# Hand-scheduled raw-engine kernel for a pre-norm SSM mixer layer followed by a ternary-weight FFN, over 16 blocks of 512 tokens

A Trainium2 kernel in raw Bass, reviewed for correctness before it was run.

## The reference

~~~python
import numpy as np
import jax
import jax.numpy as jnp
def _softmax(x, axis=-1):
    return jax.nn.softmax(x, axis=axis)
def _gelu(x):
    return jax.nn.gelu(x, approximate=True)
def _silu(x):
    return jax.nn.silu(x)
def _sigmoid(x):
    return jax.nn.sigmoid(x)
def _layernorm(x, axis=-1, eps=1e-05):
    m = jnp.mean(x, axis=axis, keepdims=True)
    v = jnp.var(x, axis=axis, keepdims=True)
    return (x - m) / jnp.sqrt(v + eps)
def _scatter_add(tgt, idx, src, axis=0):
    return tgt.at[idx].add(src)
def _segment_sum(src, seg, n):
    return jax.ops.segment_sum(src, seg, n)
kernel_name = 'mk_seq_preln_d1_jaxref_r4_333e51'
def setup_inputs(seed: int=0):
    np.random.seed(seed)
    _w = jnp.asarray
    def _L0_attn_setup():
        import jax, jax.numpy as jnp
        import numpy as np
        D_MODEL, D_STATE, D_CONV, EXPAND, NHEADS, NGROUPS = (256, 16, 4, 2, 8, 1)
        D_INNER = D_MODEL * EXPAND
        HEADDIM = D_INNER // NHEADS
        D_XBC = D_INNER + 2 * NGROUPS * D_STATE
        D_IN_PROJ = 3 * D_INNER + D_XBC + NHEADS
        BATCH, SEQLEN = (2, 512)
        LN_EPS = 1e-05
        def _silu(x):
            return x * jax.nn.sigmoid(x)
        key = jax.random.key(seed)
        ks = jax.random.split(key, 8)
        u = jax.random.normal(ks[0], (BATCH, SEQLEN, D_MODEL), dtype=jnp.float32)
        W_in = jax.random.normal(ks[1], (D_IN_PROJ, D_MODEL), jnp.float32) / np.sqrt(D_MODEL)
        conv_w = jax.random.normal(ks[2], (D_XBC, 1, D_CONV), jnp.float32) / np.sqrt(D_CONV)
        conv_b = jnp.zeros((D_XBC,), jnp.float32)
        dt = jnp.exp(jax.random.uniform(ks[3], (NHEADS,)) * (np.log(0.1) - np.log(0.001)) + np.log(0.001))
        dt_bias = dt + jnp.log(-jnp.expm1(-dt))
        A_log = jnp.log(jax.random.uniform(ks[4], (NHEADS,), minval=0.9, maxval=0.999))
        D_param = jnp.ones((NHEADS,), jnp.float32)
        ln_gamma = jnp.ones((D_INNER,), jnp.float32)
        ln_beta = jnp.zeros((D_INNER,), jnp.float32)
        W_gate = jax.random.normal(ks[5], (D_INNER, D_INNER), jnp.float32) / np.sqrt(D_INNER)
        b_gate = jnp.zeros((D_INNER,), jnp.float32)
        W_out = jax.random.normal(ks[6], (D_MODEL, 2 * D_INNER), jnp.float32) / np.sqrt(2 * D_INNER)
        return dict(u=u, W_in=W_in, conv_w=conv_w, conv_b=conv_b, dt_bias=dt_bias, A_log=A_log, D_param=D_param, ln_gamma=ln_gamma, ln_beta=ln_beta, W_gate=W_gate, b_gate=b_gate, W_out=W_out)
    _L0_attn_in = _L0_attn_setup()
    def _L0_ffn_setup():
        import jax, jax.numpy as jnp
        import numpy as np
        EPS = 1e-06
        LN_EPS = 1e-05
        def _absmean_core(W):
            gamma = jnp.mean(jnp.abs(W)) + EPS
            Ws = W / gamma
            Wq = jnp.sign(Ws) * jnp.minimum(jnp.round(jnp.abs(Ws)), 1.0)
            return (Wq, gamma)
        @jax.custom_vjp
        def absmean(W):
            return _absmean_core(W)[0]
        def _absmean_fwd(W):
            Wq, gamma = _absmean_core(W)
            return (Wq, gamma)
        def _absmean_bwd(gamma, g):
            return (g / gamma,)
        absmean.defvjp(_absmean_fwd, _absmean_bwd)
        def layernorm(x, w, b, eps=LN_EPS):
            mu = jnp.mean(x, axis=-1, keepdims=True)
            var = jnp.mean((x - mu) ** 2, axis=-1, keepdims=True)
            return (x - mu) * jax.lax.rsqrt(var + eps) * w + b
        key = jax.random.key(seed)
        k1, k2, k3 = jax.random.split(key, 3)
        d, h = (256, 1024)
        B, T = (8, 512)
        return {'x': jax.random.normal(k1, (B, T, d), jnp.float32), 'W_fc': jax.random.normal(k2, (h, d), jnp.float32), 'ln_w': jnp.ones((h,), jnp.float32), 'ln_b': jnp.zeros((h,), jnp.float32), 'W_proj': jax.random.normal(k3, (d, h), jnp.float32)}
    _L0_ffn_in = _L0_ffn_setup()
    _d = {'L0_attn_u': _L0_attn_in['u'], 'L0_attn_W_in': _L0_attn_in['W_in'], 'L0_attn_conv_w': _L0_attn_in['conv_w'], 'L0_attn_conv_b': _L0_attn_in['conv_b'], 'L0_attn_dt_bias': _L0_attn_in['dt_bias'], 'L0_attn_A_log': _L0_attn_in['A_log'], 'L0_attn_D_param': _L0_attn_in['D_param'], 'L0_attn_ln_gamma': _L0_attn_in['ln_gamma'], 'L0_attn_ln_beta': _L0_attn_in['ln_beta'], 'L0_attn_W_gate': _L0_attn_in['W_gate'], 'L0_attn_b_gate': _L0_attn_in['b_gate'], 'L0_attn_W_out': _L0_attn_in['W_out'], 'L0_ffn_W_fc': _L0_ffn_in['W_fc'], 'L0_ffn_ln_w': _L0_ffn_in['ln_w'], 'L0_ffn_ln_b': _L0_ffn_in['ln_b'], 'L0_ffn_W_proj': _L0_ffn_in['W_proj']}
    _x0 = _d['L0_attn_u']
    _d['L0_attn_u'] = jax.random.normal(jax.random.fold_in(jax.random.key(seed), 1), (8, 1024, 256), dtype=_x0.dtype)
    del _x0
    return _d
def reference(L0_attn_u, L0_attn_W_in, L0_attn_conv_w, L0_attn_conv_b, L0_attn_dt_bias, L0_attn_A_log, L0_attn_D_param, L0_attn_ln_gamma, L0_attn_ln_beta, L0_attn_W_gate, L0_attn_b_gate, L0_attn_W_out, L0_ffn_W_fc, L0_ffn_ln_w, L0_ffn_ln_b, L0_ffn_W_proj):
    def _L0_attn_ref(u, W_in, conv_w, conv_b, dt_bias, A_log, D_param, ln_gamma, ln_beta, W_gate, b_gate, W_out):
        import jax, jax.numpy as jnp
        import numpy as np
        D_MODEL, D_STATE, D_CONV, EXPAND, NHEADS, NGROUPS = (256, 16, 4, 2, 8, 1)
        D_INNER = D_MODEL * EXPAND
        HEADDIM = D_INNER // NHEADS
        D_XBC = D_INNER + 2 * NGROUPS * D_STATE
        D_IN_PROJ = 3 * D_INNER + D_XBC + NHEADS
        BATCH, SEQLEN = (2, 512)
        LN_EPS = 1e-05
        def _silu(x):
            return x * jax.nn.sigmoid(x)
        B, L, _ = u.shape
        zxbcdt = u @ W_in.T
        z0 = zxbcdt[..., :D_INNER]
        x0 = zxbcdt[..., D_INNER:2 * D_INNER]
        xBC = zxbcdt[..., 3 * D_INNER:3 * D_INNER + D_XBC]
        dt = jax.nn.softplus(zxbcdt[..., -NHEADS:] + dt_bias)
        A = -jnp.exp(A_log)
        xBC_c = jnp.transpose(xBC, (0, 2, 1))
        xBC_c = jax.lax.conv_general_dilated(xBC_c, conv_w, window_strides=(1,), padding=[(D_CONV - 1, 0)], dimension_numbers=('NCH', 'OIH', 'NCH'), feature_group_count=D_XBC)
        xBC = _silu(jnp.transpose(xBC_c, (0, 2, 1)) + conv_b)
        x = xBC[..., :D_INNER].reshape(B, L, NHEADS, HEADDIM)
        Bm = xBC[..., D_INNER:D_INNER + D_STATE]
        Cm = xBC[..., D_INNER + D_STATE:]
        def step(h, inp):
            x_t, B_t, C_t, dt_t = inp
            dA = jnp.exp(dt_t * A)[:, :, None, None]
            h = dA * h + dt_t[:, :, None, None] * x_t[..., None] * B_t[:, None, None, :]
            y_t = jnp.einsum('bhpn,bn->bhp', h, C_t) + D_param[None, :, None] * x_t
            return (h, y_t)
        h0 = jnp.zeros((B, NHEADS, HEADDIM, D_STATE), u.dtype)
        xs = (jnp.moveaxis(x, 1, 0), jnp.moveaxis(Bm, 1, 0), jnp.moveaxis(Cm, 1, 0), jnp.moveaxis(dt, 1, 0))
        _, y = jax.lax.scan(step, h0, xs)
        y = jnp.moveaxis(y, 0, 1).reshape(B, L, D_INNER)
        mu = y.mean(-1, keepdims=True)
        var = ((y - mu) ** 2).mean(-1, keepdims=True)
        y = (y - mu) * jax.lax.rsqrt(var + LN_EPS) * ln_gamma + ln_beta
        gate = jax.nn.sigmoid(y @ W_gate.T + b_gate)
        y = gate * y
        mlp_skip = _silu(z0) * x0
        return jnp.concatenate([mlp_skip, y], axis=-1) @ W_out.T
    def _L0_ffn_ref(x, W_fc, ln_w, ln_b, W_proj):
        import jax, jax.numpy as jnp
        import numpy as np
        EPS = 1e-06
        LN_EPS = 1e-05
        def _absmean_core(W):
            gamma = jnp.mean(jnp.abs(W)) + EPS
            Ws = W / gamma
            Wq = jnp.sign(Ws) * jnp.minimum(jnp.round(jnp.abs(Ws)), 1.0)
            return (Wq, gamma)
        @jax.custom_vjp
        def absmean(W):
            return _absmean_core(W)[0]
        def _absmean_fwd(W):
            Wq, gamma = _absmean_core(W)
            return (Wq, gamma)
        def _absmean_bwd(gamma, g):
            return (g / gamma,)
        absmean.defvjp(_absmean_fwd, _absmean_bwd)
        def layernorm(x, w, b, eps=LN_EPS):
            mu = jnp.mean(x, axis=-1, keepdims=True)
            var = jnp.mean((x - mu) ** 2, axis=-1, keepdims=True)
            return (x - mu) * jax.lax.rsqrt(var + eps) * w + b
        h = jnp.einsum('btd,hd->bth', x, absmean(W_fc))
        h = jax.nn.gelu(h, approximate=False)
        h = layernorm(h, ln_w, ln_b)
        return jnp.einsum('bth,dh->btd', h, absmean(W_proj))
    x = L0_attn_u
    x = x + _L0_attn_ref(_layernorm(x, axis=-1), L0_attn_W_in, L0_attn_conv_w, L0_attn_conv_b, L0_attn_dt_bias, L0_attn_A_log, L0_attn_D_param, L0_attn_ln_gamma, L0_attn_ln_beta, L0_attn_W_gate, L0_attn_b_gate, L0_attn_W_out)
    x = x + _L0_ffn_ref(_layernorm(x, axis=-1), L0_ffn_W_fc, L0_ffn_ln_w, L0_ffn_ln_b, L0_ffn_W_proj)
    return x
_drawn_inputs = setup_inputs
def setup_inputs(seed=0):
    import zlib
    import numpy as np
    out = dict(_drawn_inputs(seed))
    spreads = {'L0_attn_conv_b': (0.0, 0.1),
     'L0_attn_D_param': (1.0, 0.2),
     'L0_attn_ln_gamma': (1.0, 0.2),
     'L0_attn_ln_beta': (0.0, 0.1),
     'L0_attn_b_gate': (0.0, 0.516),
     'L0_ffn_ln_w': (1.0, 0.2),
     'L0_ffn_ln_b': (0.0, 0.1)}
    factors = {'L0_attn_A_log': 8.0}
    for name, (base, spread) in spreads.items():
        noise = np.random.default_rng([zlib.crc32(name.encode()), seed]).standard_normal(out[name].shape)
        drawn = base * np.exp(spread * noise) if base else spread * noise
        out[name] = jnp.asarray(drawn.astype(out[name].dtype))
    for name, factor in factors.items():
        out[name] = (out[name] * factor).astype(out[name].dtype)
    return out
~~~

## The kernel

A first version; none has passed the check yet.

The kernel computes the whole layer on one core with five explicit engine queues. Build-time tokens of the form (semaphore, count) order all cross-engine traffic. Each block is split into three generators: `gen_a` (norm, projections, conv), `gen_b` (chunked scan, gate, output projection) and `gen_c` (FFN). `run` interleaves these by estimated PE time, so stages of neighbouring blocks overlap. Matmul accuracy comes from fp16 hi/lo splits, and staging buffers are aliased so that everything fits in SBUF.

~~~python
from contextlib import ExitStack
import numpy as np
import concourse.bass as bass
import concourse.mybir as mybir
from concourse.alu_op_type import AluOpType as ALU
P = 128
T = 512
NBLK = 16
NCH = 4
DM = 256
DI = 512
SW = 64.0
SMALL = {}
_at = 0
for _n, _w in (("dtb", 8), ("alog", 8), ("dcol", 4), ("lng", 4), ("lnb", 4), ("bg", 4), ("cw", 20), ("cb", 5),
               ("lnw", 8), ("lnbf", 8)):
    SMALL[_n] = (_at, _at + _w)
    _at += _w
NSMALL = _at
class Engine:
    def __init__(self, sem):
        self.sem = sem
        self.count = 0
        self.queue = []
        self.met = {}
    def wait(self, *tokens):
        for t in tokens:
            if t is None:
                continue
            if isinstance(t, list):
                self.wait(*t)
                continue
            sem, value = t
            if self.met.get(id(sem), 0) >= value:
                continue
            self.met[id(sem)] = value
            self.queue.append(lambda e, sem=sem, value=value: e.wait_ge(sem, value))
    def do(self, waits, name, *args, **kw):
        self.wait(*waits)
        self.count += 1
        sem = self.sem
        method = {
            "matmul": lambda e: e.matmul(*args, **kw), "transpose": lambda e: e.transpose(*args, **kw),
            "activation": lambda e: e.activation(*args, **kw),
            "tensor_tensor": lambda e: e.tensor_tensor(*args, **kw),
            "tensor_scalar": lambda e: e.tensor_scalar(*args, **kw),
            "scalar_tensor_tensor": lambda e: e.scalar_tensor_tensor(*args, **kw),
            "tensor_copy": lambda e: e.tensor_copy(*args, **kw), "memset": lambda e: e.memset(*args, **kw),
            "bn_stats": lambda e: e.bn_stats(*args, **kw), "bn_aggr": lambda e: e.bn_aggr(*args, **kw),
        }[name]
        self.queue.append(lambda e: method(e).then_inc(sem, 1))
        return (sem, self.count)
    def quiet(self, name, *args, **kw):
        if name == "matmul":
            self.queue.append(lambda e: e.matmul(*args, **kw))
        else:
            self.queue.append(lambda e: e.transpose(*args, **kw))
    def dma(self, waits, sem, value, out, in_):
        self.wait(*waits)
        self.queue.append(lambda e: e.dma_start(out, in_).then_inc(sem, 16))
        return (sem, value)
def build(nc, x_d, small_d, const_d, win_d, wg_d, wout_d, wfc_d, wpj_d, out_d):
    f32 = mybir.dt.float32
    f16 = mybir.dt.float16
    ACT = mybir.ActivationFunctionType
    ctx = ExitStack()
    with ctx:
        def sb(name, shape, dt=f32):
            return ctx.enter_context(nc.sbuf_tensor(name, shape, dt))
        def sem(name):
            return ctx.enter_context(nc.semaphore(name))
        PE, V, A, G, SP = (Engine(sem(n)) for n in ("s_pe", "s_dve", "s_act", "s_pool", "s_sp"))
        s_x = [sem(f"s_x{n}") for n in range(3)]
        s_o = [sem(f"s_o{n}") for n in range(2)]
        s_w = [sem(f"s_w{n}") for n in range(7)]
        small = sb("small", [P, NSMALL])
        const = sb("const", [P, 5 * P])
        ident, maskf, smask = const[:, 0:P], const[:, P:2 * P], const[:, 3 * P:4 * P]
        rep = const[0:16, 4 * P:5 * P]
        ul = sb("ul", [P, 2, P], f16)
        upto, after = ul[:, 0, :], ul[:, 1, :]
        def sm(n):
            return small[:, SMALL[n][0]:SMALL[n][1]]
        NIN = 1024 + 512 + 48 + 8
        XS0, BC0, DT0 = 1024, 1536, 1584
        win = sb("win", [P, 2, 2, NIN], f16)
        wg = sb("wg", [P, 2, 4, DI], f16)
        wout = sb("wout", [P, 2, 8, DM], f16)
        wfc = sb("wfc", [P, 2, 1024], f16)
        wpj = sb("wpj", [P, 8, DM], f16)
        r0 = sb("r0", [P, DM])
        aneg = sb("aneg", [P, 8])
        bgh = sb("bgh", [P, 4])
        cws = sb("cws", [P, 5, 4])
        gam = sb("gam", [P, 4])
        x = sb("x", [P, 3, NCH, DM])
        x2 = sb("x2", [P, 2, NCH, DM])
        xn = sb("xn", [P, NCH, DM])
        xnT = sb("xnT", [P, 2, 2, T], f16)
        x3T = sb("x3T", [P, 2, 2, T], f16)
        cat = sb("cat", [P, 2, 2, 4, T], f16)
        caty = sb("caty", [P, 2, 4, T], f16)
        xbuf = sb("xbuf", [P, 5, T + 3])
        cv = sb("cv", [P, 2, 5, T])
        ct = sb("ct", [16, T])
        sz = sb("sz", [P, 2, T])
        Xd = sb("Xd", [P, NCH, T])
        EM = sb("EM", [P, 8, P])
        rh = sb("rh", [P, 2, 8, P], f16)
        ec = sb("ec", [P, T])
        dec = sb("dec", [P, NCH])
        BE = sb("BE", [P, NCH, 8, 16])
        yT = sb("yT", [P, 4, T])
        yhl = sb("yhl", [P, 2, 4, T], f16)
        th = sb("th", [P, T])
        gy = th
        h = sb("h", [P, NCH, 1024])
        hT = sb("hT", [P, 2, 8, T], f16)
        st1 = sb("st1", [P, NCH, 6])
        mv1 = sb("mv1", [P, NCH, 2])
        rs1 = sb("rs1", [P, NCH])
        st3 = sb("st3", [P, NCH, 6])
        mv3 = sb("mv3", [P, NCH, 2])
        rs3 = sb("rs3", [P, NCH])
        sty = sb("sty", [P, NCH, 6])
        mvy = sb("mvy", [P, NCH, 2])
        rsy = sb("rsy", [P, NCH])
        sth = sb("sth", [P, NCH, 2, 6])
        mvh = sb("mvh", [P, NCH, 2])
        rsh = sb("rsh", [P, NCH])
        u = sb("u", [P, 2, NCH, 8])
        dtt = sb("dtt", [P, 6, NCH, 8])
        ahl = sb("ahl", [P, 2, NCH, 8], f16)
        arep = th[:, :].bitcast(f16).rearrange("p (q c e n) -> p q c e n", q=2, c=NCH, e=8)
        esuf = sb("esuf", [P, NCH, 8])
        Gm = sb("Gm", [P, 2, P])
        ones = Gm[:, 0, :]
        S = sb("S", [P, 3, P])
        banks = [ctx.enter_context(nc.psum_tensor(f"bank{n}", [P, T], f32)) for n in range(8)]
        free = [(b, None) for b in banks]
        def take():
            return free.pop(0)
        def give(bank, token):
            free.append((bank, token))
        dn = {}
        x_v = x_d.rearrange("b (i c p) d -> (b i) p c d", c=NCH, p=P)
        out_v = out_d.rearrange("b (i c p) d -> (b i) p c d", c=NCH, p=P)
        def load_x(i):
            return SP.dma([dn.get(("x_read", i - 3))], s_x[i % 3], 16 * (i // 3 + 1), x[:, i % 3, :, :], x_v[i])
        dn["x", 0] = load_x(0)
        tc = SP.dma([], s_w[0], 16, const[:, :], const_d)
        ts = SP.dma([], s_w[1], 16, small[:, :], small_d)
        wst = h[:, :, :].rearrange("p c f -> p (c f)")[:, 0:2 * NIN].rearrange("p (k n) -> p k n", k=2)
        for k in range(2):
            wsrc = win_d[k * P:(k + 1) * P, :]
            for n, (a, b, o) in enumerate(((0, 1024, 0), (1536, 2048, XS0), (2048, 2064, BC0), (2064, 2080, BC0 + 32),
                                           (2080, 2088, DT0))):
                tw = SP.dma([], s_w[2], 16 * (5 * k + n + 1), wst[:, k, o:o + b - a], wsrc[:, a:b])
        wgs, wos = yT[:, :, :], Xd[:, :, :].rearrange("p c t -> p (c t)").rearrange("p (k n) -> p k n", k=8)
        hTf = hT[:, :, :, :].rearrange("p a f t -> p (a f t)").bitcast(f32)
        wfs, wps = hTf[:, 0:2048], hTf[:, 2048:4096]
        twg = SP.dma([], s_w[3], 16, wgs, wg_d.rearrange("(k p) n -> p k n", p=P))
        two = SP.dma([], s_w[4], 16, wos, wout_d.rearrange("(k p) n -> p k n", p=P))
        twf = SP.dma([], s_w[5], 16, wfs.rearrange("p (k n) -> p k n", k=2), wfc_d.rearrange("(k p) n -> p k n", p=P))
        twp = SP.dma([], s_w[6], 16, wps.rearrange("p (k n) -> p k n", k=8), wpj_d.rearrange("(k p) n -> p k n", p=P))
        pad = V.do([], "memset", wst[:, :, BC0 + 16:BC0 + 32], 0.0)
        t_ones = V.do([], "memset", ones, 1.0)
        t_ul = V.do([tc], "tensor_copy", ul[:, :, :], const[:, P:3 * P].rearrange("p (a b) -> p a b", a=2))
        t_cw = V.do([ts], "tensor_scalar", cws[:, :, :], sm("cw").rearrange("p (j k) -> p j k", j=5), 1.0 / SW, None,
                    ALU.mult)
        t_bg = V.do([ts], "tensor_scalar", bgh[:, :], sm("bg"), 0.5, None, ALU.mult)
        a = A.do([tw, pad, ts, tc], "activation", win[:, 0, :, :], wst, ACT.Copy, scale=SW)
        t_win = V.do([a, tw], "scalar_tensor_tensor", win[:, 1, :, :].rearrange("p k n -> p (k n)"),
                     wst.rearrange("p k n -> p (k n)"), SW, win[:, 0, :, :].rearrange("p k n -> p (k n)"),
                     ALU.mult, ALU.subtract)
        dn["h_free"] = t_win
        a = A.do([ts], "activation", aneg[:, :], sm("alog"), ACT.Exp)
        t_an = V.do([a], "tensor_scalar", aneg[:, :], aneg[:, :], -1.0, None, ALU.mult)
        def prep_rest():
            a1 = A.do([twg], "activation", wg[:, 0, :, :], wgs, ACT.Copy, scale=SW)
            dn["wg"] = V.do([a1], "scalar_tensor_tensor", wg[:, 1, :, :].rearrange("p k n -> p (k n)"),
                            wgs.rearrange("p k n -> p (k n)"), SW, wg[:, 0, :, :].rearrange("p k n -> p (k n)"),
                            ALU.mult, ALU.subtract)
            for half, s in ((0, SW), (1, SW / 2)):
                k0 = 4 * half
                a1 = A.do([two], "activation", wout[:, 0, k0:k0 + 4, :], wos[:, k0:k0 + 4, :], ACT.Copy, scale=s)
                dn["wout"] = V.do([a1], "scalar_tensor_tensor",
                                  wout[:, 1, k0:k0 + 4, :].rearrange("p k n -> p (k n)"),
                                  wos[:, k0:k0 + 4, :].rearrange("p k n -> p (k n)"), s,
                                  wout[:, 0, k0:k0 + 4, :].rearrange("p k n -> p (k n)"), ALU.mult, ALU.subtract)
            yield 0
            habs = h[:, 0:2, :].rearrange("p c f -> p (c f)")
            hab2 = h[:, 2:4, :].rearrange("p c f -> p (c f)")
            a1 = A.do([twf, t_win], "activation", habs, wfs, ACT.Abs, accum_out=gam[:, 0:1])
            a2 = A.do([twp], "activation", hab2, wps, ACT.Abs, accum_out=gam[:, 1:2])
            b, f = take()
            m = PE.do([a1, a2, t_ones, f], "matmul", b[:, 0:2], ones, gam[:, 0:2], start=True, stop=True)
            dn["Gm_read", 0] = m
            v = V.do([m], "tensor_scalar", gam[:, 2:4], b[:, 0:2], 1.0 / 262144.0, 1e-6, ALU.mult, ALU.add)
            v = V.do([v], "tensor_scalar", gam[:, 2:4], gam[:, 2:4], 0.5, None, ALU.mult)
            v = V.do([v], "tensor_scalar", gam[:, 0:2], gam[:, 2:4], -1.0, None, ALU.mult)
            give(b, v)
            yield 0
            neg = h[:, 0:2, :].rearrange("p c f -> p (c f)")
            for n, (src, dst) in enumerate(((wfs, wfc[:, :, :].rearrange("p k n -> p (k n)")),
                                            (wps, wpj[:, :, :].rearrange("p k n -> p (k n)")))):
                below = V.do([v, a2], "tensor_scalar", neg, src, gam[:, n:n + 1], None, ALU.is_lt)
                v = V.do([below], "scalar_tensor_tensor", dst, src, gam[:, 2 + n:3 + n], neg, ALU.is_gt, ALU.subtract)
                yield 0
            dn["wq"] = v
            bhl = hT[:, :, 0:2, :].rearrange("p a f t -> p a (f t)").rearrange("p a (k m) -> p a k m", k=8)
            bsrc = sm("lnbf").unsqueeze(2).broadcast_to([P, 8, P])
            v1 = V.do([v], "tensor_copy", bhl[:, 0], bsrc)
            v2 = V.do([v1], "tensor_tensor", bhl[:, 1], bsrc, bhl[:, 0], ALU.subtract)
            b, f = take()
            PE.wait(v1, v2, f)
            for k in range(8):
                for part in range(2):
                    m = PE.do([], "matmul", b[:, 0:DM], bhl[:, part, k, :], wpj[:, k, :],
                              start=(k == 0 and part == 0), stop=(k == 7 and part == 1))
            dn["r0"] = V.do([m], "tensor_copy", r0[:, :], b[:, 0:DM])
            give(b, dn["r0"])
            dn["hT_read"] = m
            dn["h_free"] = v
            yield 0
        mhalf = sb("mhalf", [P, NCH])
        t_mh = V.do([], "memset", mhalf[:, :], -0.5)
        def rsqrt(waits, dst, var):
            v = V.do(waits, "tensor_scalar", dst, var, 1e-5, None, ALU.add)
            return G.do([v, t_mh], "tensor_tensor", dst, dst, mhalf[:, 0:dst.shape[1]], ALU.pow)
        def ln_T(src, src_t, st, mv, rs, dst, key, i):
            for c in range(NCH):
                b1 = V.do([src_t], "bn_stats", st[:, c, :], src[:, c, :])
            for c in range(NCH):
                b2 = V.do([b1], "bn_aggr", mv[:, c, :], st[:, c, :])
            r = rsqrt([b2], rs[:, :], mv[:, :, 1])
            yield 0
            n = [V.do([r, dn.get("xn_read")], "tensor_scalar", xn[:, c, :], src[:, c, :], mv[:, c, 0:1],
                      rs[:, c:c + 1], ALU.subtract, ALU.mult) for c in range(NCH)]
            dn[key, "norm", i] = n[-1]
            for k in range(2):
                b, f = take()
                PE.wait(f, tc)
                for c in range(NCH):
                    m = PE.do([n[c]], "transpose", b[:, c * P:(c + 1) * P], xn[:, c, k * P:(k + 1) * P], ident)
                a = A.do([m, dn.get((key, "read", i - 1))], "activation", dst[:, 0, k, :], b[:, :], ACT.Copy)
                v = V.do([a], "tensor_tensor", dst[:, 1, k, :], b[:, :], dst[:, 0, k, :], ALU.subtract)
                give(b, v)
                if k == 1:
                    dn["xn_read"] = m
                yield 0.44
            dn[key, i] = v
        def three(b_ap, lhs, rhs, waits, ks):
            PE.wait(*waits)
            seq = [(k, q) for k in ks for q in ((0, 0), (0, 1), (1, 0))]
            for n, (k, (p, q)) in enumerate(seq):
                if n + 1 < len(seq):
                    PE.quiet("matmul", b_ap, lhs(p, k), rhs(q, k), start=(n == 0), stop=False)
                else:
                    m = PE.do([], "matmul", b_ap, lhs(p, k), rhs(q, k), start=False, stop=True)
            return m
        def gen_a(i):
            if i + 1 < NBLK:
                dn["x", i + 1] = load_x(i + 1)
            yield from ln_T(x[:, i % 3], dn["x", i], st1, mv1, rs1, xnT, "xnT", i)
            ready = dn["xnT", i]
            def fm(col, width, b):
                return three(b[0:width, :], lambda p, k: win[:, p, k, col:col + width], lambda q, k: xnT[:, q, k, :],
                             [ready, t_win, free_t], range(2))
            b, free_t = take()
            for c in range(NCH):
                m = three(b[:, 8 * c:8 * c + 8], lambda p, k: xnT[:, p, k, c * P:(c + 1) * P],
                          lambda q, k: win[:, q, k, DT0:DT0 + 8], [ready, t_win, free_t], range(2))
            dn["u", i] = V.do([m, dn.get(("u_read", i - 2))], "scalar_tensor_tensor", u[:, i % 2, :, :],
                              b[:, 0:32].rearrange("p (c e) -> p c e", c=NCH), 1.0 / SW,
                              sm("dtb").unsqueeze(1).broadcast_to([P, NCH, 8]), ALU.mult, ALU.add)
            give(b, dn["u", i])
            yield 0.7
            if i % 2 == 0:
                halo = V.do([dn.get("halo_src")], "memset", xbuf[:, :, 0:3], 0.0)
            else:
                halo = V.do([dn["halo_src"]], "tensor_copy", xbuf[:, :, 0:3], xbuf[:, :, T:T + 3])
            cs = cv[:, i % 2]
            cfree = dn.get(("cv_read", i - 2))
            for j in (4, 0, 1, 2, 3):
                w = 48 if j == 4 else P
                b, free_t = take()
                m = fm(BC0 if j == 4 else XS0 + j * P, w, b)
                a1 = A.do([m, halo], "activation", xbuf[0:w, j, 3:T + 3], b[0:w, :], ACT.Copy)
                a2 = A.do([cfree, t_cw], "activation", cs[0:w, j, :], b[0:w, :], ACT.Identity,
                          scale=cws[0:w, j, 3:4], bias=sm("cb")[0:w, j:j + 1])
                give(b, a2)
                v = a2
                for k in (2, 1, 0):
                    v = V.do([a1, v], "scalar_tensor_tensor", cs[0:w, j, :], xbuf[0:w, j, k:k + T],
                             cws[0:w, j, k:k + 1], cs[0:w, j, :], ALU.mult, ALU.add)
                if j == 4:
                    dn["conv4", i] = v
                yield 1.3
            dn["halo_src"] = v
            A.wait(dn["conv4", i])
            A.do([], "activation", cs[0:16, 4, :], cs[0:16, 4, :], ACT.Silu)
            for g in range(2):
                dn["xs", i] = A.do([v], "activation", cs[:, 2 * g:2 * g + 2, :], cs[:, 2 * g:2 * g + 2, :], ACT.Silu)
            yield 0
            for j in range(4):
                b, free_t = take()
                m = fm(j * P, P, b)
                a = A.do([m, dn.get(("sz_read", j % 2))], "activation", sz[:, j % 2, :], b[:, :], ACT.Silu, scale=1.0 / SW)
                give(b, a)
                yield 1.3
                b, free_t = take()
                m = fm(DI + j * P, P, b)
                v = V.do([m, a], "scalar_tensor_tensor", sz[:, j % 2, :], b[:, :], 1.0 / SW, sz[:, j % 2, :],
                         ALU.mult, ALU.mult)
                give(b, v)
                a = A.do([v, dn.get(("cat_read", i - 2))], "activation", cat[:, i % 2, 0, j, :], sz[:, j % 2, :], ACT.Copy)
                dn["sz_read", j % 2] = G.do([a, dn.get(("cat_read", i - 2))], "tensor_tensor", cat[:, i % 2, 1, j, :], sz[:, j % 2, :], cat[:, i % 2, 0, j, :],
                                     ALU.subtract)
                yield 1.3
            dn["xnT", "read", i] = m
            dn["cat", i] = dn["sz_read", 1]
        def gen_b(i):
            cs = cv[:, i % 2]
            ui = u[:, i % 2]
            e_, w_, l_, dt, a_, d_ = (dtt[:, n] for n in range(6))
            v0 = V.do([dn["u", i], dn.get("dt_read")], "scalar_tensor_tensor", e_, ui, -1.0, ui, ALU.mult, ALU.min)
            t_ct = A.do([dn["conv4", i], dn.get("ct_read")], "activation", ct[:, :], cs[32:48, 4, :], ACT.Silu)
            A.queue.append(lambda e: e.preload_act_table_set("natural_log_exp_and_others"))
            a0 = A.do([v0], "activation", e_, e_, ACT.Exp)
            v1 = V.do([a0], "tensor_scalar", w_, e_, 1.0, None, ALU.add)
            v2 = V.do([v1], "scalar_tensor_tensor", d_, w_, 1.0, e_, ALU.subtract, ALU.subtract)
            a1 = A.do([v1], "activation", l_, w_, ACT.Ln)
            v3 = V.do([a1], "scalar_tensor_tensor", dt, ui, 0.0, l_, ALU.max, ALU.add)
            dn["u_read", i] = v3
            t_dt = V.do([v3, v2], "tensor_tensor", dt, dt, d_, ALU.subtract)
            v4 = V.do([t_dt, t_an], "tensor_tensor", a_, dt, aneg[:, :].unsqueeze(1).broadcast_to([P, NCH, 8]),
                      ALU.mult)
            v5 = V.do([v4, dn.get("ahl_read")], "tensor_copy", ahl[:, 0], a_)
            t_a = V.do([v5], "tensor_tensor", ahl[:, 1], a_, ahl[:, 0], ALU.subtract)
            v6 = V.do([t_a, dn.get("gy_read")], "tensor_copy", arep[:, 0], ahl[:, 0].unsqueeze(3).broadcast_to([P, NCH, 8, 16]))
            v7 = V.do([], "tensor_copy", arep[:, 1], ahl[:, 1].unsqueeze(3).broadcast_to([P, NCH, 8, 16]))
            def seg(c):
                for q in range(2):
                    t = G.do([t_a, dn.get("rh_read"), t_ul], "tensor_tensor", rh[:, q],
                             ahl[:, q, c, :].unsqueeze(2).broadcast_to([P, 8, P]),
                             upto.unsqueeze(1).broadcast_to([P, 8, P]), ALU.mult)
                dn["rh", i, c] = t
            seg(0)
            yield 0
            b, f = take()
            PE.wait(v7, f, t_ul)
            for c in range(NCH):
                for q in range(2):
                    m = PE.do([], "matmul", b[:, c * P:(c + 1) * P], arep[:, q, c, :, :], upto,
                              start=(q == 0), stop=(q == 1))
            t_ec = A.do([m, dn.get("ec_read")], "activation", ec[:, :], b[:, :], ACT.Exp)
            give(b, t_ec)
            b, f = take()
            PE.wait(f)
            for q in range(2):
                m = PE.do([t_a], "matmul", b[:, 0:32], after, ahl[:, q].rearrange("p c e -> p (c e)"),
                          start=(q == 0), stop=(q == 1))
            t_es = A.do([m, dn.get("esuf_read")], "activation", esuf[:, :, :].rearrange("p c e -> p (c e)"),
                        b[:, 0:32], ACT.Exp)
            give(b, t_es)
            yield 0.5
            for j in range(4):
                t_xd = A.do([dn["xs", i], dn.get("yT_read")], "activation", yT[:, j, :], cs[:, j, :], ACT.Copy,
                            scale=sm("dcol")[:, j:j + 1])
            b, f = take()
            m = PE.do([t_ct, dn["xs", i], f], "matmul", b[:, :], rep, ct[:, :], start=True, stop=True)
            t_dc = V.do([t_ec], "tensor_copy", dec[:, :], ec[:, :].rearrange("p (c t) -> p c t", c=NCH)[:, :, P - 1])
            t_ce = V.do([m, t_dc], "tensor_tensor", ec[:, :], b[:, :], ec[:, :], ALU.mult)
            give(b, t_ce)
            b, f = take()
            PE.wait(f)
            for c in range(NCH):
                m = PE.do([], "transpose", b[:, 16 * c:16 * c + 16], cs[0:16, 4, c * P:(c + 1) * P],
                          ident[0:16, 0:16])
            t_be = V.do([m, t_es, dn.get("BE_read")], "tensor_tensor", BE[:, :, :, :],
                        b[:, 0:64].rearrange("p (c n) -> p c n", c=NCH).unsqueeze(2).broadcast_to([P, NCH, 8, 16]),
                        esuf[:, :, :].unsqueeze(3).broadcast_to([P, NCH, 8, 16]), ALU.mult)
            dn["esuf_read"] = t_be
            give(b, t_be)
            yield 1.2
            bu, fu = take()
            PE.wait(fu)
            for c in range(NCH):
                cc = slice(c * P, (c + 1) * P)
                first = i % 2 == 0 and c == 0
                b, f = take()
                m = PE.do([f], "matmul", b[:, 0:P], cs[0:16, 4, cc], ct[:, cc], start=True, stop=True)
                t_g = V.do([m, dn.get(("Gm_read", c % 2))], "tensor_tensor", Gm[:, c % 2, :], b[:, 0:P], maskf,
                           ALU.mult)
                give(b, t_g)
                b, f = take()
                PE.wait(f)
                for j in range(4):
                    m = PE.do([], "transpose", b[:, j * P:(j + 1) * P], cs[:, j, cc], ident)
                t_X = V.do([m, t_dt, dn.get("Xd_read"), dn.get("wout")], "tensor_tensor",
                           Xd[:, c, :].rearrange("p (e q) -> p e q", e=8), b[:, :].rearrange("p (e q) -> p e q", e=8),
                           dt[:, c, :].unsqueeze(2).broadcast_to([P, 8, 64]), ALU.mult)
                give(b, t_X)
                yield 0.7
                for half in range(2):
                    b, f = take()
                    PE.wait(f, dn["rh", i, c])
                    for q in range(2):
                        m = PE.do([], "matmul", b[:, :], after,
                                  rh[:, q, 4 * half:4 * half + 4, :].rearrange("p e t -> p (e t)"),
                                  start=(q == 0), stop=(q == 1))
                    t_E = A.do([m, dn.get("EM_read")], "activation",
                               EM[:, 4 * half:4 * half + 4, :].rearrange("p e t -> p (e t)"), b[:, :], ACT.Exp)
                    give(b, t_E)
                dn["rh_read"] = m
                if c + 1 < NCH:
                    seg(c + 1)
                else:
                    dn["ahl_read"] = dn["rh", i, c]
                t_M = V.do([t_E, t_g], "tensor_tensor", EM[:, :, :], EM[:, :, :],
                           Gm[:, c % 2, :].unsqueeze(1).broadcast_to([P, 8, P]), ALU.mult)
                dn["Gm_read", c % 2] = t_M
                yield 0.9
                for j in range(4):
                    m = PE.do([t_X, t_be], "matmul", bu[32 * j:32 * j + 32, cc],
                              BE[:, c, 2 * j:2 * j + 2, :].rearrange("p e n -> p (e n)"), Xd[:, c, j * P:(j + 1) * P],
                              start=True, stop=True)
                so, sn = dn.get("slot", 0), (dn.get("slot", 0) + 1) % 3
                dn["slot"] = sn
                if first:
                    v = V.do([m, dn.get(("S_read", sn)), tc], "tensor_tensor", S[:, sn, :], bu[:, cc], smask, ALU.mult)
                else:
                    v = V.do([m, dn.get(("S_read", sn)), dn["S"], t_ce], "scalar_tensor_tensor", S[:, sn, :],
                             S[:, so, :], dec[:, c:c + 1], bu[:, cc], ALU.mult, ALU.add)
                    v = V.do([v], "tensor_tensor", S[:, sn, :], S[:, sn, :], smask, ALU.mult)
                s_old = dn.get("S")
                dn["S"] = v
                if c == NCH - 1:
                    give(bu, v)
                    dn["BE_read"] = m
                yield 0.3
                b, f = take()
                PE.wait(f, t_M, t_ce)
                for j in range(4):
                    for e in range(2):
                        m = PE.do([], "matmul", b[64 * e:64 * e + 64, j * P:(j + 1) * P],
                                  Xd[:, c, j * P + 64 * e:j * P + 64 * e + 64], EM[:, 2 * j + e, :],
                                  start=True, stop=first, skip_group_check=True)
                    if not first:
                        m = PE.do([s_old], "matmul", b[:, j * P:(j + 1) * P], S[32 * j:32 * j + 32, so, :],
                                  ec[32 * j:32 * j + 32, cc], start=False, stop=True, skip_group_check=True)
                dn["EM_read"] = m
                dn["S_read", so] = m
                t_y = V.do([m, t_xd], "tensor_tensor", yT[:, :, cc], yT[:, :, cc],
                           b[:, :].rearrange("p (j t) -> p j t", j=4), ALU.add)
                give(b, t_y)
                yield 1.4
                b, f = take()
                PE.wait(f)
                for j in range(4):
                    mt = PE.do([t_y], "transpose", b[:, j * P:(j + 1) * P], yT[:, j, cc], ident)
                v = V.do([mt], "bn_stats", sty[:, c, :], b[:, :])
                v = V.do([v], "bn_aggr", mvy[:, c, :], sty[:, c, :])
                v = rsqrt([v], rsy[:, c:c + 1], mvy[:, c, 1:2])
                t_n = V.do([v], "tensor_scalar", Xd[:, c, :], b[:, :], mvy[:, c, 0:1], rsy[:, c:c + 1],
                           ALU.subtract, ALU.mult)
                give(b, t_n)
                yield 0.45
            dn["ec_read"] = m
            dn["cv_read", i] = [m, t_xd]
            dn["ct_read"] = m
            dn["dt_read"] = t_X
            for j in range(4):
                b, f = take()
                PE.wait(f, t_n)
                for c in range(NCH):
                    m = PE.do([], "transpose", b[:, c * P:(c + 1) * P], Xd[:, c, j * P:(j + 1) * P], ident)
                a = A.do([m, mt], "activation", yT[:, j, :], b[:, :], ACT.Identity, scale=sm("lng")[:, j:j + 1],
                         bias=sm("lnb")[:, j:j + 1])
                give(b, a)
                a = A.do([a, dn.get("yhl_read")], "activation", yhl[:, 0, j, :], yT[:, j, :], ACT.Copy)
                t_yl = G.do([a, dn.get("yhl_read")], "tensor_tensor", yhl[:, 1, j, :], yT[:, j, :], yhl[:, 0, j, :], ALU.subtract)
                yield 0.45
            dn["Xd_read"] = m
            for g in range(4):
                b, f = take()
                m = three(b[:, :], lambda p, k: wg[:, p, k, g * P:(g + 1) * P], lambda q, k: yhl[:, q, k, :],
                          [f, t_yl, dn["wg"]], range(4))
                a = A.do([m, dn.get("gy_read"), t_bg], "activation", th[:, :], b[:, :], ACT.Tanh, scale=0.5 / SW,
                         bias=bgh[:, g:g + 1])
                give(b, a)
                v = V.do([a, t_yl], "scalar_tensor_tensor", gy[:, :], th[:, :], 1.0, yT[:, g, :],
                         ALU.add, ALU.mult)
                a = A.do([v, dn.get("caty_read")], "activation", caty[:, 0, g, :], gy[:, :], ACT.Copy)
                t_gl = G.do([a, dn.get("caty_read")], "tensor_tensor", caty[:, 1, g, :], gy[:, :], caty[:, 0, g, :], ALU.subtract)
                dn["gy_read"] = t_gl
                yield 2.6
            dn["yT_read"] = [v, t_yl]
            dn["yhl_read"] = m
            for g in range(2):
                b, f = take()
                for c in (2 * g, 2 * g + 1):
                    def lhs(p, k):
                        t = cat[:, i % 2, p, k, :] if k < 4 else caty[:, p, k - 4, :]
                        return t[:, c * P:(c + 1) * P]
                    m = three(b[:, (c % 2) * DM:(c % 2 + 1) * DM], lhs, lambda q, k: wout[:, q, k, :],
                              [f, t_gl, dn["cat", i], dn["wout"]], range(8))
                    yield 2.6
                v = V.do([m, dn["x", i], dn.get(("x2_read", i - 2))], "scalar_tensor_tensor",
                         x2[:, i % 2, 2 * g:2 * g + 2, :].rearrange("p c d -> p (c d)"), b[:, :], 1.0 / SW,
                         x[:, i % 3, 2 * g:2 * g + 2, :].rearrange("p c d -> p (c d)"), ALU.mult, ALU.add)
                give(b, v)
            dn["cat_read", i] = m
            dn["caty_read"] = m
            dn["x_read", i] = v
            dn["x2", i] = v
            yield 0
        def gen_c(i):
            xi = x2[:, i % 2]
            yield from ln_T(xi, dn["x2", i], st3, mv3, rs3, x3T, "x3T", i)
            t_r = [G.do([dn["x3T", "norm", i], dn["r0"]], "tensor_tensor", xi[:, 2 * g:2 * g + 2, :],
                        xi[:, 2 * g:2 * g + 2, :], r0[:, :].unsqueeze(1).broadcast_to([P, 2, DM]), ALU.add)
                   for g in range(2)]
            t_h = []
            for c in range(NCH):
                for n in range(2):
                    b, f = take()
                    PE.wait(f, dn["x3T", i], dn["wq"])
                    for k in range(2):
                        for p in range(2):
                            m = PE.do([], "matmul", b[:, :], x3T[:, p, k, c * P:(c + 1) * P],
                                      wfc[:, k, n * T:(n + 1) * T], start=(k == 0 and p == 0), stop=(k == 1 and p == 1))
                    a = A.do([m, dn["h_free"]], "activation", h[:, c, n * T:(n + 1) * T], b[:, :], ACT.Gelu)
                    give(b, a)
                    v = V.do([a], "bn_stats", sth[:, c, n, :], h[:, c, n * T:(n + 1) * T])
                    yield 0.9
                v = V.do([v], "bn_aggr", mvh[:, c, :], sth[:, c, :, :].rearrange("p n s -> p (n s)"))
                v = rsqrt([v], rsh[:, c:c + 1], mvh[:, c, 1:2])
                t_h.append(V.do([v], "tensor_scalar", h[:, c, :], h[:, c, :], mvh[:, c, 0:1], rsh[:, c:c + 1],
                                ALU.subtract, ALU.mult))
            dn["x3T", "read", i] = m
            for k in range(8):
                b, f = take()
                PE.wait(f)
                for c in range(NCH):
                    m = PE.do([t_h[c]], "transpose", b[:, c * P:(c + 1) * P], h[:, c, k * P:(k + 1) * P], ident)
                a = A.do([m, dn["hT_read"]], "activation", hT[:, 0, k, :], b[:, :], ACT.Copy,
                         scale=sm("lnw")[:, k:k + 1])
                v = V.do([a], "scalar_tensor_tensor", hT[:, 1, k, :], b[:, :], sm("lnw")[:, k:k + 1], hT[:, 0, k, :],
                         ALU.mult, ALU.subtract)
                give(b, v)
                yield 0.45
            dn["h_free"] = m
            for g in range(2):
                b, f = take()
                PE.wait(f, v)
                for c in (2 * g, 2 * g + 1):
                    for k in range(8):
                        for p in range(2):
                            m = PE.do([], "matmul", b[:, (c % 2) * DM:(c % 2 + 1) * DM],
                                      hT[:, p, k, c * P:(c + 1) * P], wpj[:, k, :], start=(k == 0 and p == 0),
                                      stop=(k == 7 and p == 1))
                    yield 1.75
                vo = V.do([m, t_r[g]], "tensor_tensor", xi[:, 2 * g:2 * g + 2, :].rearrange("p c d -> p (c d)"),
                          b[:, :], xi[:, 2 * g:2 * g + 2, :].rearrange("p c d -> p (c d)"), ALU.add)
                give(b, vo)
            dn["hT_read"] = m
            dn["x2_read", i] = SP.dma([vo], s_o[i % 2], 16 * (i // 2 + 1), out_v[i], xi)
            yield 0
        def run(gens):
            live = [[0.0, total, g] for total, g in gens]
            while live:
                at = min(live, key=lambda s: s[0] / s[1])
                try:
                    at[0] += next(at[2]) + 0.05
                except StopIteration:
                    live.remove(at)
        run([(20.0, gen_a(0)), (1.0, prep_rest())])
        for i in range(NBLK + 1):
            gens = []
            if i < NBLK:
                gens.append((40.0, gen_b(i)))
            if i + 1 < NBLK:
                gens.append((20.0, gen_a(i + 1)))
            if i >= 1:
                gens.append((18.0, gen_c(i - 1)))
            run(gens)
        SP.wait(dn["x2_read", NBLK - 2], dn["x2_read", NBLK - 1])
        block = ctx.enter_context(nc.Block())
        @block.sync
        def _(eng):
            for q in SP.queue:
                q(eng)
        @block.gpsimd
        def _(eng):
            for q in G.queue:
                q(eng)
        @block.scalar
        def _(eng):
            for q in A.queue:
                q(eng)
        @block.vector
        def _(eng):
            for q in V.queue:
                q(eng)
        @block.tensor
        def _(eng):
            for q in PE.queue:
                q(eng)
def kernel(**inputs):
    import concourse.bacc as bacc
    from concourse.bass_utils import run_bass_kernel_spmd
    g = {n: np.asarray(v) for n, v in inputs.items()}
    f = np.float32
    def cols(v, k):
        return np.ascontiguousarray(v.reshape(k, P).T)
    def spread(v):
        return np.broadcast_to(v, (P, v.shape[0]))
    cw = np.zeros((P, 5, 4), f)
    cb = np.zeros((P, 5), f)
    w, bias = g["L0_attn_conv_w"][:, 0, :], g["L0_attn_conv_b"]
    for j in range(4):
        cw[:, j, :] = w[j * P:(j + 1) * P]
        cb[:, j] = bias[j * P:(j + 1) * P]
    cw[0:16, 4], cw[32:48, 4] = w[512:528], w[528:544]
    cb[0:16, 4], cb[32:48, 4] = bias[512:528], bias[528:544]
    small = np.concatenate([
        spread(g["L0_attn_dt_bias"]), spread(g["L0_attn_A_log"]), cols(np.repeat(g["L0_attn_D_param"], 64), 4),
        cols(g["L0_attn_ln_gamma"], 4), cols(g["L0_attn_ln_beta"], 4), cols(g["L0_attn_b_gate"], 4),
        cw.reshape(P, 20), cb, cols(g["L0_ffn_ln_w"], 8), cols(g["L0_ffn_ln_b"], 8)], axis=1)
    r = np.arange(P)
    const = np.concatenate([
        np.eye(P, dtype=f), (r[:, None] <= r[None, :]).astype(f), (r[:, None] > r[None, :]).astype(f),
        ((r[:, None] // 16) % 2 == r[None, :] // 64).astype(f), (r[:, None] == r[None, :] % 16).astype(f)], axis=1)
    arrays = {
        "x": g["L0_attn_u"], "small": np.ascontiguousarray(small), "consts": const,
        "win": np.ascontiguousarray(g["L0_attn_W_in"].T), "wg": np.ascontiguousarray(g["L0_attn_W_gate"].T),
        "wout": np.ascontiguousarray(g["L0_attn_W_out"].T), "wfc": np.ascontiguousarray(g["L0_ffn_W_fc"].T),
        "wpj": np.ascontiguousarray(g["L0_ffn_W_proj"].T),
    }
    nc = bacc.Bacc("TRN2", target_bir_lowering=False, num_devices=1)
    args = [nc.dram_tensor("in_" + n, v.shape, mybir.dt.from_np(v.dtype), kind="ExternalInput").ap()
            for n, v in arrays.items()]
    out = nc.dram_tensor("out_y", (8, 1024, DM), mybir.dt.float32, kind="ExternalOutput").ap()
    build(nc, *args, out)
    res = run_bass_kernel_spmd(nc, [{"in_" + n: v for n, v in arrays.items()}], core_ids=[0])
    return res.results[0]["out_y"]
~~~

## The check

The check is the build for the chip, then a run in the instruction-level simulator with its race detector on. The run must end, and the outputs must be finite and agree with the reference within bounds. The ways it can end:

A. it passes
B. a data race: two accesses to the same memory (SBUF, PSUM or DRAM) that nothing orders, a PSUM bank conflict among them
C. a semaphore race: a wait that different increments can meet, or an increment or clear that is not ordered with a wait and can change what the wait sees
D. deadlock or hang: instructions wait on each other for ever, whether the build finds the cycle, the simulator stops, or the run times out
E. NaN or inf turns up in an output or on the way
F. wrong values: finite, but they differ from the reference by more than the check allows
G. a read of memory that was never written or still holds another tile's data, or an access out of bounds
H. the build refuses the kernel: no space, an operand or instruction that the hardware rules do not allow, or a check of the builder such as low-precision accumulation
I. the chip stops the program with an error

## The review, before the run

**Deadlock and semaphore counts.** Every wait names a token returned by an earlier `do` or `dma`. The five in-order queues therefore follow one build order, and no cycle can form. `s_w[2]` takes ten DMAs and is waited at 160, its full total. `s_x[i % 3]` is raised again only after `x_read` of block i-3, and `s_o[i % 2]` only after the x2 slot was released. Each of these waits has one possible set of increments.

**PSUM.** There are eight banks, and `take`/`give` carry the last reader's token, which PE waits on before writing. For `bu`, PE writes chunk c+1 only after `t_X`, which follows the V read of chunk c in V's queue. In the y bank, `start=True` clears only the written-bits of the bank and quadrants it writes. Column blocks finish one j at a time, so the later `start=False` matmul adds correctly.

**Aliases.** These were closed:
- `arep` over `th`: `gy_read` before the write, and the wg matmul after the arep reads.
- `wgs` in `yT`: the conv token that A waits for comes after the wg split in V's queue.
- `wos` in `Xd`: `dn.get("wout")`.
- `bhl` in `hT`: it follows the last quantisation op, and `hT_read` guards the next write.
- `S` rotates three slots guarded by `S_read`.

**Space.** The SBUF sum is about 212.5 kB per partition. The Trainium skill page "SBUF — State Buffer" gives about 208 KiB (212,992 B) usable. It fits, barely.

**Mathematics.** The column offsets of W_in, conv taps, decay sums, `smask`, the 1/64 scales, tanh gate with SW/2, ternary thresholds and `r0` bias term all agree with the reference.

**Build doubts.** Matmuls start at partition 96 (`S[32 * j:32 * j + 32, ...]`, j=3), one lhsT is three-dimensional (`arep[:, q, c, :, :]`), and Pool is given `ALU.pow`. The skill page "TensorE: Matmul & The Clock Gate" lists 96 among the tile positions.

**Unwritten read.** For odd i, `"tensor_copy", xbuf[:, :, 0:3], xbuf[:, :, T:T + 3]` covers all 128 partitions of j=4. Only partitions 0–47 of that row are ever written at columns 512–514. NaN is copied into partitions 48–127, but every consumer slices `[0:w]` with w=48, so nothing reaches the output. It matters only if the simulator objects to the copy itself.

**Least trusted place: `xn` in `ln_T`.** One buffer `xn = sb("xn", [P, NCH, DM])` serves both `gen_a` and `gen_c`. `ln_T` writes it, transposes k=0, executes `yield 0.44`, then transposes k=1. The guard `dn["xn_read"]` is set only when `k == 1`, so a user who enters between the two halves sees an old token.

`run` settles whether that happens. From iteration 1 the three generators start at 0:
- Their first yields give b = 0.05/40 = 0.00125, a = 0.05/20 = 0.0025, c = 0.05/18 = 0.00278.
- Next b runs, to 0.60/40 = 0.015.
- Then a runs its norm and k=0, to 0.54/20 = 0.027.
- Then c, at 0.00278, runs its own norm into the same `xn` together with its k=0.
- Only afterwards does a, at 0.027, transpose k=1.

So `xnT[:, :, 1, :]` of block i+1 receives features 128–255 of the normalised `x2` of block i-1. This occurs in iterations 1 to 14, so blocks 2 to 15 are hit.

The race detector has nothing to report here. Before c's norm, V has already waited for a's k=0 transposes, through the `a` token of the hi/lo subtraction. PE has waited for c's `n[c]` before a's k=1 transposes. All accesses are ordered, but in the wrong order. The result is finite, since the wrong features are still normalised values. The error is large: half the projection input belongs to another block.

Chances: A 2%, B 5%, C 1%, D 1%, E 14%, F 54%, G 12%, H 10%, I 1%.

Forecast: F.

## The result

The version read memory that it had not written, or went out of bounds.

~~~text
RuntimeError: Attempt to read data for sbuf tensor xbuf (id: 26) accessed memory that's partially uninitialized
~~~

## The repair

A later version passed the same check. Against the failing version:

~~~diff
--- before.py
+++ after.py
@@ -143,6 +143,7 @@
         def give(bank, token):
             free.append((bank, token))
         dn = {}
+        dn["halo_src"] = V.do([], "memset", xbuf[:, 4, :], 0.0)
         x_v = x_d.rearrange("b (i c p) d -> (b i) p c d", c=NCH, p=P)
         out_v = out_d.rearrange("b (i c p) d -> (b i) p c d", c=NCH, p=P)
         def load_x(i):
@@ -246,10 +247,9 @@
                 a = A.do([m, dn.get((key, "read", i - 1))], "activation", dst[:, 0, k, :], b[:, :], ACT.Copy)
                 v = V.do([a], "tensor_tensor", dst[:, 1, k, :], b[:, :], dst[:, 0, k, :], ALU.subtract)
                 give(b, v)
-                if k == 1:
-                    dn["xn_read"] = m
-                yield 0.44
+            dn["xn_read"] = m
             dn[key, i] = v
+            yield 0.88
         def three(b_ap, lhs, rhs, waits, ks):
             PE.wait(*waits)
             seq = [(k, q) for k in ks for q in ((0, 0), (0, 1), (1, 0))]
@@ -442,13 +442,14 @@
                 yield 0.3
                 b, f = take()
                 PE.wait(f, t_M, t_ce)
+                off = None
                 for j in range(4):
                     for e in range(2):
                         m = PE.do([], "matmul", b[64 * e:64 * e + 64, j * P:(j + 1) * P],
                                   Xd[:, c, j * P + 64 * e:j * P + 64 * e + 64], EM[:, 2 * j + e, :],
                                   start=True, stop=first, skip_group_check=True)
                     if not first:
-                        m = PE.do([s_old], "matmul", b[:, j * P:(j + 1) * P], S[32 * j:32 * j + 32, so, :],
+                        m = off = PE.do([s_old, off], "matmul", b[:, j * P:(j + 1) * P], S[32 * j:32 * j + 32, so, :],
                                   ec[32 * j:32 * j + 32, cc], start=False, stop=True, skip_group_check=True)
                 dn["EM_read"] = m
                 dn["S_read", so] = m
~~~

## Which parts matter

Each of these was run through the same check:

- only the part of the repair at lines 146 to 146 (from `x_v = x_d.rearrange("b (i c p) d -> (b i) p c d", c=NCH, p=P)`) of the failing version: failed with a data race ("PsumBankConflict: PSUM bank conflict (core 0): PE WRITE(bank7) and the earlier PE WRITE(bank7) both use PSUM bank 7, partitions 0-31, and nothing orders them: the earlier instruction is PE instruction #227 and engine PE is only synchronized with PE instructions through #220. PSUM collision: two Tensor Engine matmuls from different row tiles (stationary operands at SBUF partitions 0 and 32, tiling mode 32x128) write the same PSUM bank quadrant (partitions 0-127 and 0-127) without ordering. The PE array runs different row tiles of one tiling mode concurren")
- only the part of the repair at lines 249 to 253 (from `if k == 1:`) of the failing version: read memory that it had not written, or went out of bounds, as before
- only the part of the repair at lines 445 to 445 (from `for j in range(4):`) of the failing version: read memory that it had not written, or went out of bounds, as before
- the repair without its part at lines 146 to 146 (from `x_v = x_d.rearrange("b (i c p) d -> (b i) p c d", c=NCH, p=P)`) of the failing version: read memory that it had not written, or went out of bounds, as before
- the repair without its part at lines 249 to 253 (from `if k == 1:`) of the failing version: gave wrong values ("output 0 (8, 1024, 256): relative error 6.112e-01 (under 2e-2 is asked for); farthest at (2, 391, 2): -38.9503059387207 for 60.15302658081055")
- the repair without its part at lines 451 to 451 (from `m = PE.do([s_old], "matmul", b[:, j * P:(j + 1) * P], S[32 * j:32 * j `) of the failing version: failed with a data race ("PsumBankConflict: PSUM bank conflict (core 0): PE WRITE(bank7) and the earlier PE WRITE(bank7) both use PSUM bank 7, partitions 0-31, and nothing orders them: the earlier instruction is PE instruction #227 and engine PE is only synchronized with PE instructions through #220. PSUM collision: two Tensor Engine matmuls from different row tiles (stationary operands at SBUF partitions 0 and 32, tiling mode 32x128) write the same PSUM bank quadrant (partitions 0-127 and 0-127) without ordering. The PE array runs different row tiles of one tiling mode concurren")

## Why

**The fault.** The halo copy of odd blocks reads more of `xbuf` than was ever written:

`halo = V.do([dn["halo_src"]], "tensor_copy", xbuf[:, :, 0:3], xbuf[:, :, T:T + 3])`

The source covers 128 partitions, five rows and columns 512 to 514. Those columns have one writer, the activation into `xbuf[0:w, j, 3:T + 3]`, where `w = 48 if j == 4 else P`.

- Rows 0 to 3 are written on all 128 partitions.
- Row 4 is written on partitions 0 to 47 only, because it holds the two 16-wide groups B and C at partitions 0 and 32.

The copy therefore reads 80 × 3 = 240 never-written elements out of 1920. That matches the tool's word "partially":

"Attempt to read data for sbuf tensor xbuf (id: 26) accessed memory that's partially uninitialized"

**When.** Block 0 is even and takes the memset branch. Block 1 is the first odd block. `gen_a(1)` is run beside `gen_b(0)` in the first trip of the main loop, so the copy is refused early, long before outputs could be compared.

The message names no instruction. The only other reads of `xbuf` are the conv taps, `xbuf[0:w, j, k:k + T]`. They stay inside `w` partitions and columns 0 to 513, which `halo` and `a1` have written. Only the copy is left.

**The repair.** The line that removes it is

`dn["halo_src"] = V.do([], "memset", xbuf[:, 4, :], 0.0)`

It gives row 4 defined zeros on every partition. In V's queue the wait for `b1` in `ln_T` stands between this memset and block 0's halo memset and covers this one, and the activation into `xbuf` waits for that halo. The large memset therefore cannot land on top of new data.

This cures the unwritten read, because the bytes are now defined. It does not change any result: partitions 48 to 127 of row 4 are copied but never used. Copying row 4 on partitions 0 to 47 only should also work (not run).

**What the runs decide.**
- Each run without the memset ends with the same read failure.
- With the memset alone, the check goes on to a PSUM bank conflict.
- With the memset and the `off` chain, it gets as far as comparing outputs and reports wrong values, so the read fault is gone.

**The other two parts** have nothing to do with this message, but the check needs both.
- The `xn_read` part removes the yield between the two halves of `ln_T`, so another generator cannot overwrite `xn` in between. Without it the relative error is 6.112e-01, farthest at (2, 391, 2). That point lies in block 2 × 2 + 0 = 4.
- The `off` chain orders the K=32 matmuls that read `S[32 * j:32 * j + 32, so, :]`. They sit in different row tiles and write one bank. With the memset but without the chain the tool reports a conflict between stationary operands at partitions 0 and 32, which are j = 0 and j = 1.

**Not settled.** No run narrows the copy in place of the memset. No run shows whether the unwritten bytes would ever have changed an output.

## On a chip

This read should do no harm on a chip: the copy would move stale bytes into partitions 48 to 127 of row 4, and the conv taps, the only readers besides the halo copy itself, read partitions 0 to 47 of that row. The skill page "VectorE: DVE Perf Modes" describes the 128 lanes as independent, so those bytes do not reach the used partitions. No chip run is shown.

## The review in hindsight

The review found the failing line and worked out the right partitions, 48 to 127, then chose another letter. The step left unfinished was "nothing reaches the output. It matters only if the simulator objects to the copy itself." It followed the value to the output, but left open whether the read itself is refused, and gave G 12%.

The order of events also pointed to G. The copy runs in block 1, in the first trip of the main loop. By the review's own account the `xn` overwrite starts in iteration 1, and it shows only when outputs are compared. A refused read stops the run first.

The `xn` finding was right: the run without that part gave wrong values, and the farthest point lies in block 4, inside the predicted blocks 2 to 15. It was a real fault, but not the first.

One further fault was passed over. "Column blocks finish one j at a time, so the later `start=False` matmul adds correctly" covers the written-bits only. The operands `S[32 * j:32 * j + 32, so, :]` start at four different row tiles and write one bank, which the two runs with the memset but without the `off` chain report as a conflict, for the tiles at partitions 0 and 32.

## What to carry to other kernels

For every copy or other read over a whole tile, compare its partitions and columns with those the writers cover, row by row. A narrower row inside a full-width tile is one place to look, and a read of unwritten bytes can fail the check even when nobody uses the copied value.

When several faults are found, put them in order of execution: a refused read comes before any comparison of outputs. For matmuls with K below 128 that share a PSUM bank quadrant, also check the start partitions of their operands, since different row tiles of one tiling mode need an explicit order.
